# A change to a kernel

A Trainium2 kernel in Tile for eight cores. Each change is traced through the code before it is run; then its result is given, and at the end why.

## The inputs

From the reference program:

~~~python
kernel_name = 'mk_adj_resnorm_d2_adj_r2_68d674'
_drawn_inputs = setup_float32
def setup_float32(seed: int=0):
    np.random.seed(seed)
    _w = jnp.asarray
    def _rec_inputs():
        import jax
        import jax.numpy as jnp
        _gk = jax.random.key(0)
        x = -0.000929 + 1 * jax.random.normal(jax.random.fold_in(_gk, 1), (8192, 64), jnp.float32)
        _a = jax.random.bernoulli(jax.random.fold_in(_gk, 2), 0.000488281, (8192, 8192))
        _a = jnp.logical_or(_a, jnp.swapaxes(_a, -1, -2))
        _a = jnp.logical_or(_a, jnp.eye(8192, dtype=bool))
        _af = _a.astype(jnp.float32)
        adj = _af
        return (x, adj)
    x, adj = _rec_inputs()
    def _L0_gnn_setup():
        import jax, jax.numpy as jnp
        import numpy as np
        N = 8192
        D_IN = 64
        D_OUT = 64
        EDGE_P = 0.002
        key = jax.random.key(0)
        kx, ka, kw = jax.random.split(key, 3)
        X = jax.random.normal(kx, (N, D_IN), dtype=jnp.float32)
        adj = (jax.random.uniform(ka, (N, N)) < EDGE_P).astype(jnp.float32)
        W = jax.random.normal(kw, (D_OUT, 2 * D_IN), dtype=jnp.float32) * (1.0 / np.sqrt(2 * D_IN))
        return {'X': X, 'adj': adj, 'W': W}
    _L0_gnn_all = _L0_gnn_setup()
    _L0_gnn_in = {k: v for k, v in _L0_gnn_all.items() if k in ('W',)}
    del _L0_gnn_all
    def _L1_gnn_setup():
        import jax, jax.numpy as jnp
        import numpy as np
        N = 8192
        IN_C = 64
        OUT_C = 64
        key = jax.random.key(0)
        k1, k2, k3 = jax.random.split(key, 3)
        x = jax.random.normal(k1, (N, IN_C), dtype=jnp.float32)
        adj = jax.random.uniform(k2, (N, N), dtype=jnp.float32)
        scale = jnp.sqrt(6.0 / (IN_C + OUT_C))
        weight = jax.random.uniform(k3, (IN_C, OUT_C), dtype=jnp.float32, minval=-scale, maxval=scale)
        return {'x': x, 'adj': adj, 'weight': weight}
    _L1_gnn_all = _L1_gnn_setup()
    _L1_gnn_in = {k: v for k, v in _L1_gnn_all.items() if k in ('weight',)}
    del _L1_gnn_all
    return {'x': x, 'adj': adj, 'L0_gnn_W': _L0_gnn_in['W'], 'L1_gnn_weight': _L1_gnn_in['weight']}
def setup_float32(seed=0):
    import zlib
    import numpy as np
    out = dict(_drawn_inputs(seed))
    spreads = {}
    factors = {}
    for name, (base, spread) in spreads.items():
        noise = np.random.default_rng([zlib.crc32(name.encode()), seed]).standard_normal(out[name].shape)
        drawn = base * np.exp(spread * noise) if base else spread * noise
        out[name] = jnp.asarray(drawn.astype(out[name].dtype))
    for name, factor in factors.items():
        out[name] = (out[name] * factor).astype(out[name].dtype)
    return out
def setup_inputs():
    return {k: jnp.asarray(v).astype(jnp.bfloat16) for k, v in setup_float32(0).items()}
~~~

## The kernel

This version passes the check below.

~~~python
from contextlib import ExitStack
from concourse import bass, mybir
from concourse.libnrt import PhysicalAddress
from concourse.masks import make_identity
from concourse.replica_groups import get_dma_mask_from_physical, logical_to_physical_core_id
BF = mybir.dt.bfloat16
F32 = mybir.dt.float32
ALU = mybir.AluOpType
ACTF = mybir.ActivationFunctionType
ET = mybir.EngineType
N, D, R = 8192, 64, 8
NT = 8
NCH = 64
EPS = 1e-5
GROUPS = [list(range(8))]
def input_shard_spec():
    return {}
def kernel(tc, ins, outs):
    nc = tc.nc
    x, adj, W, Wg = ins["x"], ins["adj"], ins["L0_gnn_W"], ins["L1_gnn_weight"]
    out = outs[0]
    pid = nc.gpsimd.partition_id()
    with ExitStack() as st:
        big = st.enter_context(tc.sbuf_pool(name="big", bufs=1))
        shr = st.enter_context(tc.sbuf_pool(name="shr", bufs=1))
        work = st.enter_context(tc.sbuf_pool(name="work", bufs=2))
        stage = st.enter_context(tc.sbuf_pool(name="stage", bufs=7))
        pT = st.enter_context(tc.psum_pool(name="pT", bufs=2))
        pL = st.enter_context(tc.psum_pool(name="pL", bufs=2))
        pM = st.enter_context(tc.psum_pool(name="pM", bufs=2))
        pA = st.enter_context(tc.psum_pool(name="pA", bufs=1))
        xs = shr.tile([128, R, NT * D], BF, name="xs", tag="s0")
        sT = shr.tile([128, R, 4, 128], BF, name="sT", tag="s1")
        wsb = big.tile([D, 2 * D], BF, name="wsb")
        wg = big.tile([D, D], BF, name="wg")
        at = [big.tile([128, 32, 128, 2], BF, name=f"at{t}") for t in range(NT)]
        ident = big.tile([128, 128], BF, name="ident")
        identf = big.tile([128, 128], F32, name="identf")
        ye = big.tile([128, NCH, 66], BF, name="ye")
        wt = big.tile([128, 2, 2 * D], BF, name="wt")
        wcc = big.tile([D, D], BF, name="wcc")
        xm = big.tile([128, NT, D], BF, name="xm")
        sx = big.tile([128, 4, 128], BF, name="sx")
        xw1 = big.tile([128, NT, D], F32, name="xw1")
        x1 = big.tile([128, NT, 2, D], BF, name="x1")
        zm = [big.tile([128, 1, D], BF, name=f"zm{t}") for t in range(NT)]
        epst = big.tile([128, 1], F32, name="epst")
        epsd = big.tile([128, 1], F32, name="epsd")
        with tc.manual_schedule(engines={ET.PE, ET.SP, ET.DVE, ET.Activation, ET.Pool}):
            xv = x[:, :].rearrange("(g r kp t) f -> g kp r (t f)", g=4, r=R, t=NT)
            for g in range(4):
                nc.sync.dma_start(out=xs[32 * g:32 * g + 32, :, :], in_=xv[g])
            pid_sp = nc.sync.partition_id()
            nc.vector.memset(epst[:], EPS)
            warm = work.tile([128, 1], F32, name="warm")
            nc.scalar.activation(warm[:], epst[:], ACTF.Sqrt)
            pieces = {}
            def rows_of(t, ib):
                rows = adj[bass.ds(pid_sp * 256 + 2048 * ib, 256), :]
                return rows.rearrange("(kp t) (g c) -> t g kp c", t=NT, g=4)[t]
            SPLIT = {t: ((0, 4), (4, 8)) for t in range(NT - 1)}
            SPLIT[NT - 1] = ((0, 4), (4, 6), (6, 8))
            def load(t):
                for h, (r0, r1) in enumerate(SPLIT[t]):
                    for ib in range(4):
                        w = (r1 - r0) * 256
                        s = stage.tile([128, w], BF, name=f"stg{w}", bufs=7 if w == 1024 else 8)
                        nc.sync.dma_start(out=s[:], in_=rows_of(t, ib)[:, :, r0 * 256:r1 * 256])
                        if (t, h, ib) == (0, 0, 1):
                            nc.sync.dma_start(out=wsb[:], in_=W[:, :])
                        if (t, h, ib) == (0, 1, 1):
                            nc.sync.dma_start(out=wg[:], in_=Wg[:, :])
                        pieces[t, h, ib] = s
            def flip(t, ib, h, part=None):
                s = pieces[t, h, ib]
                r0, r1 = SPLIT[t][h]
                sv = s[:]
                if part is not None:
                    sv = s[:, part[0] * 256:part[1] * 256]
                    r0, r1 = r0 + part[0], r0 + part[1]
                nr = r1 - r0
                iv = sv.bitcast(F32).rearrange("p (r k b) -> p r b k", r=nr, b=4)
                of = at[t][:, r0 * 4:r1 * 4, :, :].rearrange("p a i two -> p a (i two)").bitcast(F32)
                ov = of[:, :, ib * 32:(ib + 1) * 32].rearrange("p (r b) i -> p r b i", b=4)
                nc.vector.transpose(ov, iv)
            for t in range(NT):
                load(t)
            wz = work.tile([128, 128], BF, name="wz")
            nc.vector.memset(wz[:], 0.0)
            pwz = pL.tile([128, 256], F32, name="pa")
            def warm_up(n):
                for _ in range(n):
                    nc.tensor.matmul(pwz[:, 0:128], lhsT=wz[:], rhs=wz[:], start=True, stop=True)
            warm_up(50)
            make_identity(nc, ident[:])
            nc.gpsimd.tensor_copy(identf[:], ident[:])
            nc.gpsimd.memset(ye[:, :, 64:66], 1.0)
            cen = work.tile([D, D], F32, name="cen")
            nc.vector.tensor_scalar(cen[:], ident[0:D, 0:D], 1.0 / D, None, op0=ALU.subtract)
            def xtr(r2):
                pt = pT.tile([128, 8, 128], BF, name="pt")
                for k in range(8):
                    nc.tensor.transpose(pt[:, k, :], xs[:, r2 * 2 + k // 4, (k % 4) * 128:(k % 4 + 1) * 128], ident[:])
                eng = nc.vector.tensor_copy if r2 in (1, 2) else nc.scalar.copy
                eng(sT[:, r2 * 2:r2 * 2 + 2, :, :].rearrange("p r q k -> p (r q) k"), pt[:])
            def ymm(r2):
                for r in range(2 * r2, 2 * r2 + 2):
                    py = pM.tile([128, 8, D], F32, name="pm")
                    for k in range(4):
                        nc.tensor.matmul(py[:, 2 * k:2 * k + 2, :], lhsT=sT[:, r, k, :], rhs=wt[:, 1, :], start=True, stop=True)
                    nc.scalar.copy(ye[:, r * 8:r * 8 + 8, 0:D], py[:])
            xtr(0)
            flip(0, 0, 0)
            nc.vector.memset(wt[:], 0.0)
            xtr(1)
            flip(0, 1, 0)
            pw3 = pM.tile([128, 2 * D], BF, name="pm")
            for h in range(2):
                for w in range(2):
                    nc.tensor.transpose(pw3[h * D:(h + 1) * D, w * D:(w + 1) * D], wsb[:, w * D:(w + 1) * D], ident[0:D, 0:D])
            for w in (1, 0):
                for h in range(2):
                    nc.scalar.copy(wt[h * D:(h + 1) * D, w, h * D:(h + 1) * D], pw3[h * D:(h + 1) * D, w * D:(w + 1) * D])
            wf = work.tile([D, D], F32, name="wf")
            wtc = work.tile([D, D], F32, name="wtc")
            ymm(0)
            xtr(2)
            xtr(3)
            ymm(1)
            ymm(2)
            def own_rows():
                nc.gpsimd.tensor_copy(sx[:].rearrange("p q k -> p (q k)"),
                                      sT[:].rearrange("p r q k -> p r (q k)")[:, bass.ds(pid, 1), :].rearrange("p a k -> p (a k)"))
                nc.gpsimd.tensor_copy(xm[:].rearrange("p t f -> p (t f)"),
                                      xs[:, bass.ds(pid, 1), :].rearrange("p a k -> p (a k)"))
            def xw1_mm():
                py = pM.tile([128, 8, D], F32, name="pm")
                for k in range(4):
                    nc.tensor.matmul(py[:, 2 * k:2 * k + 2, :], lhsT=sx[:, k, :], rhs=wt[:, 0, :], start=True, stop=True)
                nc.scalar.copy(xw1[:], py[:])
            def wcc_a():
                pw = pM.tile([128, 128], F32, name="pm")
                nc.tensor.matmul(pw[0:D, 0:D], lhsT=wf[:], rhs=cen[:], start=True, stop=True)
                nc.scalar.copy(wtc[:], pw[0:D, 0:D])
            def wcc_b():
                pw2 = pM.tile([128, 128], F32, name="pm")
                nc.tensor.matmul(pw2[0:D, 0:D], lhsT=wtc[:], rhs=cen[:], start=True, stop=True)
                nc.scalar.copy(wcc[:], pw2[0:D, 0:D])
            def lhs(t, r, tau):
                return at[t][:, r * 4 + tau // 2, :, tau % 2]
            pas, us = {}, {}
            def l1(t, rs):
                if t not in pas:
                    pas[t] = pL.tile([128, 256], F32, name="pa")
                for r in rs:
                    for tau in range(NT):
                        nc.tensor.matmul(pas[t][:, 0:65], lhsT=lhs(t, r, tau), rhs=ye[:, r * 8 + tau, 0:65],
                                         start=(r == 0 and tau == 0), stop=(r == R - 1 and tau == NT - 1))
            flip(0, 2, 0)
            flip(0, 3, 0)
            l1(0, range(2))
            ymm(3)
            l1(0, range(2, 4))
            own_rows()
            nc.scalar.copy(wf[:], wg[:])
            wcc_a()
            for ib in range(4):
                flip(0, ib, 1)
            l1(0, range(4, 8))
            wcc_b()
            zall = shr.tile([128, R, NT, D], BF, name="zall", tag="s0")
            yall = shr.tile([128, 2, R, 4 * D], BF, name="yall", tag="s1")
            nc.gpsimd.memset(yall[:], 0.0)
            def keep_warm(t, n):
                for _ in range(n):
                    nc.tensor.matmul(pas[t][:, 128:192], lhsT=ident[:], rhs=ident[:, 0:D], start=False, stop=False,
                                     skip_group_check=True)
            def postA(t, fast=False):
                pa = pas[t]
                deg = work.tile([128, 1], F32, name="deg")
                nc.vector.tensor_scalar(deg[:], pa[:, 64:65], 1.0, None, op0=ALU.max)
                h = work.tile([128, D], F32, name="h")
                u = work.tile([128, D], F32, name="u")
                rstd = work.tile([128, 1], F32, name="rstd")
                mv = work.tile([128, 2], F32, name="mv")
                if fast:
                    xd = work.tile([128, D], F32, name="xd")
                    nc.scalar.activation(xd[:], xm[:, t, :], ACTF.Copy, scale=deg[:])
                    nc.scalar.activation(epsd[:], deg[:], ACTF.Square, scale=EPS ** 0.5)
                    nc.vector.scalar_tensor_tensor(h[:], xw1[:, t, :], deg[:], pa[:, 0:D], op0=ALU.mult, op1=ALU.add)
                    nc.vector.scalar_tensor_tensor(u[:], h[:], 0.0, xd[:], op0=ALU.max, op1=ALU.add)
                else:
                    nc.vector.reciprocal(deg[:], deg[:])
                    nc.vector.scalar_tensor_tensor(h[:], pa[:, 0:D], deg[:], xw1[:, t, :], op0=ALU.mult, op1=ALU.add)
                    nc.vector.scalar_tensor_tensor(u[:], h[:], 0.0, xm[:, t, :], op0=ALU.max, op1=ALU.add)
                if fast:
                    st6 = work.tile([128, 6], F32, name="st6")
                    nc.vector.bn_stats(st6[:], u[:])
                    nc.vector.bn_aggr(mv[:], st6[:])
                us[t] = (u, mv, rstd)
            def post_tr(t, fast=False):
                u, mv, rstd = us[t]
                pt = pM.tile([128, 128], F32, name="pm")
                nc.tensor.transpose(pt[0:D, :], u[:], identf[:])
                uT = work.tile([D, 128], BF, name="uT")
                if fast:
                    nc.scalar.copy(uT[:], pt[0:D, :])
                    nc.scalar.activation(rstd[:], mv[:, 1:2], ACTF.Sqrt, bias=epsd[:], scale=1.0)
                else:
                    junk = work.tile([128, D], F32, name="junk")
                    nc.scalar.activation(junk[:], u[:], ACTF.Identity, scale=-1.0 / D, accum_out=mv[:, 0:1])
                    junk = work.tile([128, D], F32, name="junk")
                    nc.scalar.activation(junk[:], u[:], ACTF.Square, bias=mv[:, 0:1], accum_out=mv[:, 1:2])
                    nc.scalar.activation(rstd[:], mv[:, 1:2], ACTF.Sqrt, bias=epst[:], scale=1.0 / D)
                    nc.scalar.copy(uT[:], pt[0:D, :])
                us[t] += (uT,)
            def post_mm(t):
                u, mv, rstd, uT = us[t]
                pz = pM.tile([128, D], F32, name="pm")
                nc.tensor.matmul(pz[:], lhsT=uT[:], rhs=wcc[:], start=True, stop=True)
                us[t] += (pz,)
            def postB(t, fast=False):
                u, mv, rstd, uT, pz = us[t]
                nc.vector.reciprocal(rstd[:], rstd[:])
                if fast:
                    nc.vector.tensor_scalar(zm[t][:, 0, :], pz[:], rstd[:], None, op0=ALU.mult)
                else:
                    nc.scalar.activation(zm[t][:, 0, :], pz[:], ACTF.Copy, scale=rstd[:])
            def post_x1(t, fast=False):
                u, mv, rstd, uT, pz = us[t]
                x1f = work.tile([128, D], F32, name="x1f")
                nc.gpsimd.tensor_scalar(x1f[:], u[:], mv[:, 0:1], rstd[:],
                                        op0=ALU.subtract if fast else ALU.add, op1=ALU.mult)
                nc.gpsimd.tensor_copy(x1[:, t, 0, :], x1f[:])
                nc.gpsimd.tensor_tensor(x1[:, t, 1, :], x1f[:], x1[:, t, 0, :], op=ALU.subtract)
            acc = [pA.tile([128, 2, D], F32, name=f"acc{g}") for g in range(2)]
            acc += [pT.tile([128, 2, D], F32, name="pt") for g in range(2)]
            started = [False] * 4
            left = {(t, tau, r) for t in range(NT) for tau in range(NT) for r in range(R)}
            def l2(units):
                for t, tau, r in units:
                    left.remove((t, tau, r))
                    g = t // 2
                    done = not any(q[0] // 2 == g for q in left)
                    nc.tensor.matmul(acc[g][:, t % 2, :], lhsT=lhs(t, r, tau), rhs=zall[:, r, tau, :],
                                     start=not started[g], stop=done, skip_group_check=True)
                    started[g] = True
            def l2_x1(t):
                g = t // 2
                for k in range(2):
                    nc.tensor.matmul(acc[g][:, t % 2, :], lhsT=ident[:], rhs=x1[:, t, k, :], start=not started[g], stop=False,
                                     skip_group_check=True)
                    started[g] = True
            def avail(tmax, taumax):
                return sorted((q for q in left if q[0] <= tmax and q[1] <= taumax), key=lambda q: (q[1], q[0], q[2]))
            with tc.collective(replica_groups=GROUPS, shared_outs=[zall[:], yall[:]], sems=NT + 2) as cc:
                def send(dst, src, k):
                    inc = cc.remote_dma_broadcast_einops(dst, src, remote_sem=cc.sems[k], repeat="R p t f -> S p R t f")
                    cc.wait_inc(cc.sems[k], inc, acquire=[dst])
                def send_z(t):
                    send(zall[:, :, t:t + 1, :], zm[t][:], t)
                L = NT - 1
                xw1_mm()
                for t in range(1, NT):
                    p = t - 1
                    l2(avail(p, p - 1)[:48 if t > 4 else 32])
                    flip(t, 0, 0)
                    flip(t, 1, 0)
                    if t < 4:
                        flip(t, 2, 0)
                        flip(t, 3, 0)
                        l1(t, range(*SPLIT[t][0]))
                    if t == 1:
                        flip(t, 0, 1)
                        flip(t, 1, 1)
                    postA(p)
                    post_tr(p)
                    l2(avail(p, p - 1)[:16 if t < 5 else 30])
                    post_mm(p)
                    if t < 4:
                        if t > 1:
                            flip(t, 0, 1)
                            flip(t, 1, 1)
                        else:
                            flip(t, 2, 1)
                            flip(t, 3, 1)
                    else:
                        flip(t, 2, 0)
                        flip(t, 3, 0)
                    postB(p)
                    send_z(p)
                    post_x1(p)
                    rest = avail(p, p - 1)
                    l2(rest[:len(rest) - 6] if t == L else rest)
                    if t >= 4:
                        l1(t, range(*SPLIT[t][0]))
                    if t < 4:
                        keep_warm(t, 20)
                    if t >= 4:
                        flip(t, 0, 1)
                        flip(t, 1, 1)
                    if t > 1:
                        flip(t, 2, 1)
                        flip(t, 3, 1, (0, 2) if 4 <= t < L else None)
                    if t < L:
                        l2_x1(p)
                    if t == L:
                        own = sorted(q for q in left if q[0] == L and q[1] < p and q[2] < 4)
                        l1(t, range(*SPLIT[t][1]))
                        for ib in range(3):
                            flip(t, ib, 2)
                        flip(t, 3, 2, (0, 1))
                        l2(avail(p, p - 1) + own[:8])
                        l1(t, range(R - 2, R - 1))
                        flip(t, 3, 2, (1, 2))
                        l1(t, range(R - 1, R))
                    elif t >= 4:
                        l1(t, range(4, 6))
                        flip(t, 3, 1, (2, 4))
                        l1(t, range(6, 8))
                    else:
                        l1(t, range(4, 8))
                postA(L, True)
                l2_x1(L - 1)
                fill = sorted(avail(L, L - 1), key=lambda q: q[0] >= 4)
                l2(fill[:29])
                post_tr(L, True)
                l2(fill[29:43])
                post_mm(L)
                postB(L, True)
                send_z(L)
                post_x1(L, True)
                l2(fill[43:97])
                sq = work.tile([128, NT, D], F32, name="sq")
                var = [work.tile([128, 3], F32, name=f"var{k}") for k in range(4)]
                rs = [work.tile([128, 2], F32, name=f"rs{k}") for k in range(4)]
                def part(k, slot):
                    return yall[:, k // 2, slot, (k % 2) * 2 * D:(k % 2 + 1) * 2 * D]
                def squares(k, split=True):
                    if split:
                        st6 = work.tile([128, 6], F32, name="st6")
                        nc.vector.bn_stats(st6[:], acc[k][:, 0, :])
                    for q in range(1 if split else 0, 2):
                        nc.scalar.activation(sq[:, 2 * k + q, :], acc[k][:, q, :], ACTF.Square, scale=D ** -0.5,
                                             accum_out=var[k][:, 1 + q:2 + q])
                    if split:
                        nc.vector.bn_aggr(var[k][:, 0:2], st6[:])
                def root(k):
                    nc.scalar.activation(rs[k][:], var[k][:, 1:3], ACTF.Sqrt, bias=epst[:], scale=1.0)
                def scale(k):
                    nc.vector.reciprocal(rs[k][:], rs[k][:])
                    nc.vector.tensor_tensor(part(k, 0).rearrange("p (q f) -> p q f", q=2), acc[k][:],
                                            rs[k][:].unsqueeze(2).to_broadcast([128, 2, D]), op=ALU.mult)
                l2(avail(1, L))
                squares(0)
                root(0)
                l2(avail(3, L))
                squares(1)
                root(1)
                l2_x1(L)
                scale(0)
                l2(avail(5, L))
                scale(1)
                squares(2, False)
                root(2)
                l2(avail(7, L))
                squares(3)
                root(3)
                scale(2)
                scale(3)
                for arm in tc.SwitchCoreId([ET.Pool], n=256):
                    rank = arm.logical % 8
                    root0 = logical_to_physical_core_id(arm.logical - rank, arm.node_id_4, trn_type="TRN2")
                    pa = PhysicalAddress.from_phys(root0)
                    mask = get_dma_mask_from_physical(int(arm) % 128, root0)
                    if rank:
                        for k in range(4):
                            cc.remote_dma(part(k, rank), part(k, 0), remote_sem=cc.sems[NT + k // 2],
                                          pid=pa.pnc, routing_id=pa.rid, dma_engine_mask=mask)
                    else:
                        inc = 0
                        for q in range(1, 8):
                            ps = logical_to_physical_core_id(arm.logical + q, arm.node_id_4, trn_type="TRN2")
                            inc += bin(get_dma_mask_from_physical(ps, root0)).count("1")
                        for g in range(2):
                            cc.wait_inc(cc.sems[NT + g], 2 * inc, acquire=[yall[:, g]])
            ov = out[:, :].rearrange("(g r kp t) f -> g kp r (t f)", g=4, r=R, t=NT)
            with tc.If(pid_sp == 0):
                for h in range(2):
                    for g in range(4):
                        nc.sync.dma_start(out=ov[g][:, :, h * 256:(h + 1) * 256], in_=yall[32 * g:32 * g + 32, h, :, :])
~~~

## The check

Each version is built for the chip and then run in the instruction-level simulator with its race detector on. The run must end, and the outputs must be finite and agree with the reference within bounds. A version can fail by a data race, a semaphore race, a deadlock, NaN or inf, wrong values, a read of memory that it has not written, or a refusal by the build. The simulator fills memory that was never written with NaN and refuses most reads of bytes that still belong to an earlier tile. Tile gives a tile its slot at its first write; tiles of one tag take their slots in the order in which the code first writes them, while other ready work may be reordered; a deadlock over slots is found when the kernel is built.

## Change 1, to the kernel above

~~~diff
--- before.py
+++ after.py
@@ -339,11 +339,12 @@
                 def squares(k, split=True):
                     if split:
                         st6 = work.tile([128, 6], F32, name="st6")
-                        nc.vector.bn_stats(st6[:], acc[k][:, 0, :])
+                        bn = nc.vector.bn_stats(st6[:], acc[k][:, 0, :])
                     for q in range(1 if split else 0, 2):
-                        nc.scalar.activation(sq[:, 2 * k + q, :], acc[k][:, q, :], ACTF.Square, scale=D ** -0.5,
-                                             accum_out=var[k][:, 1 + q:2 + q])
+                        act = nc.scalar.activation(sq[:, 2 * k + q, :], acc[k][:, q, :], ACTF.Square, scale=D ** -0.5,
+                                                   accum_out=var[k][:, 1 + q:2 + q])
                     if split:
+                        tc.declare_no_dep(act.ins, bn.ins, reason="two reads of one bank")
                         nc.vector.bn_aggr(var[k][:, 0:2], st6[:])
                 def root(k):
                     nc.scalar.activation(rs[k][:], var[k][:, 1:3], ACTF.Sqrt, bias=epst[:], scale=1.0)
~~~

### Trace

1. The diff has one hunk, inside `squares(k, split=True)`. It names the result of `nc.vector.bn_stats(st6[:], acc[k][:, 0, :])` as `bn`. It names the result of `nc.scalar.activation(sq..., acc[k][:, q, :], ACTF.Square, ...)` as `act`. When `split` holds, it adds `tc.declare_no_dep(act.ins, bn.ins, reason="two reads of one bank")` before `bn_aggr`. Buffers touched: PSUM tiles `acc[0]`, `acc[1]`, `acc[3]`; SBUF `st6`, `sq`, `var[k]`. No shape, tag or semaphore changes.

2. Are the new names bound at their use? With `split=True`, `range(1, 2)` runs once with q=1, so `act` is bound, and `bn` is bound in the first branch. With `split=False` (k=2), q runs 0 and 1, `act` is bound, `bn` is not, and the guarded line is not reached. The Python names hold.

3. Which instructions does the call relate? For k=0: `bn` is VectorE reading `acc[0][:, 0, :]`, and `act` is ScalarE reading `acc[0][:, 1, :]`. The tile `[128, 2, D]` in F32 is 2*64*4 = 512 bytes per partition, padded to one 2 KiB bank. Row 0 is bytes 0-255, row 1 is bytes 256-511. Both lie in the same bank and both span 128 partitions, hence all four quadrants.

4. Do they share written bytes? `bn` writes `st6`; `act` writes `sq[:, 1, :]` and `var[0][:, 2:3]`. These are disjoint, so the only edge between the two is the PSUM bank edge. Tile serializes any same-bank pair of two engines within a tensor; the added line asks for exactly that edge to be dropped.

5. Is a read against a read in one bank harmless? The Trainium skill's PSUM page says it is not: ScalarE reading with VectorE reading on one bank and quadrant raises `PSUM_COLLISION`, disjoint columns included, and colliding reads mostly return wrong data. The reason string "two reads of one bank" describes the very pair that the page lists as an error.

6. Does another line still order `bn` and `act`? Both wait for the last TensorE write into `acc[k]`: for k=0 that is the final matmul of `l2(avail(1, L))`. This gives them a common start, not an order. `bn_aggr` follows `bn` on VectorE and reads `st6`, writing `var[0][:, 0:2]`; `act` writes column 2 of the same tile. If the overlap tracking is by bytes, columns 0-1 and 2 do not meet. Even a conservative edge would run from `act` to `bn_aggr`, which comes after `bn` and leaves `bn` against `act` open.

7. Could queue order or an earlier instruction separate them in time? For k=0, VectorE's preceding work is `postB(L, True)`, a reciprocal and a multiply, and ScalarE's is the Sqrt and copies of `post_tr(L, True)`. Between those and `squares(0)` stand 54 matmuls of `l2(fill[43:97])` and the remainder of `avail(1, L)`, so both engines are probably idle and waiting on the same TensorE tick. They would start nearly together, each reading 64 columns. The same holds for k=1 after `l2(avail(3, L))`; VectorE may be in `scale(0)` by then. For k=3, ScalarE may still be finishing the k=2 work, but nothing orders that against `bn`.

8. Do later readers stay ordered? `root(k)` reads `var[k][:, 1:3]`, which needs `bn_aggr` and `act`; those edges remain. `scale(k)` reads `acc[k][:]` on VectorE, waits on `rs[k]` from `root(k)`, and so comes after `act`. A second collision there is closed by `nc.vector.reciprocal(rs[k][:], rs[k][:])`, which precedes it and consumes the root.

9. Could the call be refused, or could it have no effect? The signature of `declare_no_dep` and any check in it are not in the printed lines; its arguments are an instruction pair and a reason, in a form like `add_manual_dep`. The printed lines show no ground for a refusal. Whether the detector counts a read pair in a bank is likewise not in the code, but the hardware rule counts it and the stated check is a race detector that includes bank conflicts.

10. Weighing: values in a simulator would come out right, no slot changes, and no unwritten byte is read. The one fault is the unordered pair of reads of one bank by VectorE and ScalarE, met first in `squares(0)`. The forecast is a bank conflict reported as a data race.

Verdict before the run: it fails with a data race (chance of passing: 20 in 100).

### Result

The version failed with a data race.

~~~text
concourse.bass_interp.WorkerRaceCondition: Worker process crashed during simulation: 2 (exit code 1), 3 (exit code 1), 4 (exit code 1), 5 (exit code 1), 6 (exit code 1), 7 (exit code 1), 8 (exit code 1)
Worker 2 raised bass_rust.PsumBankConflict: PSUM bank conflict (core 1): Activation READ(acc0_546) and the earlier DVE READ(acc0_546) both use PSUM bank 6, partitions 0-31, and nothing orders them: the earlier instruction is DVE instruction #121 and engine Activation is only synchronized with DVE instructions through #120. Two engines may not access one 2048-byte PSUM bank within the same 32-partition quadrant at the same time, reads included and whether or not their bytes overlap (here partitions 0-127 on DVE and 0-127 on Activation): the bank is one single-ported RAM per partition and the ha [cut]
Prior Instruction I-1844 : DVE BNStats wait:S[PE_88]>=1183 out=[dt.float32@st6_1843_set:[[6, 128], [1, 6]]] in=[dt.float32@acc0_546_set:[[128, 128], [1, 64]]]  update:S[DVE_88]++1 layer=timed_kernel
Current Instruction I-1845 : ACT Activation wait:S[PE_88]>=1183 out=[dt.float32@sq_1818_set+64:[[512, 128], [1, 64]], dt.float32@var0_1819_set+2:[[3, 128], [1, 1]]] in=[dt.float32@acc0_546_set+64:[[128, 128], [1, 64]], 0, 0.125, 0] func=ActivationFunctionType.Square  update:S[Activation_88]++1 layer=timed_kernel
Prior Instruction Traceback:
File "kernel.py", line 356, in kernel
squares(0)
File "kernel.py", line 342, in squares
bn = nc.vector.bn_stats(st6[:], acc[k][:, 0, :])
~~~

## Trying a fix

Steps 4 to 6 found it: `bn` (DVE #121, I-1844) and `act` (I-1845) read bank 6 of `acc0_546`, and Activation is synchronized with DVE only through #120. `bn_stats` can take a source outside that bank; row `2 * k` of `sq` is unused when `split` holds.

~~~diff
--- before.py
+++ after.py
@@ -340,10 +340,11 @@
                     if split:
                         st6 = work.tile([128, 6], F32, name="st6")
-                        bn = nc.vector.bn_stats(st6[:], acc[k][:, 0, :])
+                        nc.scalar.copy(sq[:, 2 * k, :], acc[k][:, 0, :])
+                        bn = nc.vector.bn_stats(st6[:], sq[:, 2 * k, :])
                     for q in range(1 if split else 0, 2):
                         act = nc.scalar.activation(sq[:, 2 * k + q, :], acc[k][:, q, :], ACTF.Square, scale=D ** -0.5,
                                                    accum_out=var[k][:, 1 + q:2 + q])
                     if split:
-                        tc.declare_no_dep(act.ins, bn.ins, reason="two reads of one bank")
+                        tc.declare_no_dep(act.ins, bn.ins, reason="disjoint rows of sq")
                         nc.vector.bn_aggr(var[k][:, 0:2], st6[:])
                 def root(k):
~~~

ScalarE now makes both PSUM reads in `squares`, and `bn` reads SBUF row `2 * k` after the copy. `act` writes row `2 * k + 1`, so the declared pair shares neither bytes nor a bank. `scale(k)` still follows `act`. The F32 copy keeps the values and no tile is added. The remaining risk is a refusal of a declaration where no edge exists, or a hidden second conflict; both look small. Chance of passing: 90 in 100.

The patched version passed the check.

The run confirms that the patched version passes the check; it was not run on a chip. The patch cures the fault: both PSUM reads in `squares` are now ScalarE's, and `bn_stats` may overlap the Square of row 1. It gives up the direct PSUM read for an added copy that `bn_stats` must wait for. The declared pair now shares no bytes, so the kept `declare_no_dep` likely waives nothing; no run tested the copy without it.

## Why change 1 failed

Two engines may not use one PSUM bank and quadrant at once, reads of disjoint columns included. The rule comes from the message and from the Trainium skill's PSUM page. Before the change, Tile's ordering of two engines on one bank protected these lines; the added `tc.declare_no_dep(act.ins, bn.ins, ...)` took that order away, and no other wait gave one.

A chip would be exposed too: the page measured `PSUM_COLLISION` for such read pairs, mostly with wrong data. No chip run of this kernel is shown.

The trace in hindsight. The forecast was right. Steps 3 to 6 decided it, and they hold. Step 7 says that VectorE may be in `scale(0)` by the time of `squares(1)`; the kernel writes `scale(0)` after `squares(1)`, so in the code's order VectorE reaches it only after that `bn_stats`. It also speaks of "copies" in `post_tr(L, True)`, where the fast branch has one `nc.scalar.copy`. Step 9 says that the stated check includes bank conflicts; the text of the check does not name them, and the message shows it. The 512 bytes, the offsets 0-255 and 256-511, and the 54 matmuls of `fill[43:97]` recount correctly. Step 7's common start on TensorE is confirmed by the equal waits of the two instructions. Step 9 left open whether `declare_no_dep` is refused or without effect, and whether the detector counts two reads; the message settles that it built, dropped the edge, and that reads count. Step 7's "probably idle" and its other remarks on k=1 and k=3 were guesses: the failing run stopped at `squares(0)`, and the patched version no longer has the pair for any k.

To carry over. When a change waives the dependency between two instructions on different engines, check whether both touch one PSUM bank and quadrant; two reads of disjoint columns still need an order there.
